# A change to a kernel

A Trainium2 kernel in raw Bass. Each change is traced through the code before it is run; then its result is given, and at the end why.

## The inputs

From the reference program:

~~~python
kernel_name = 'mk_macaron_d2_jaxref_r8_f25a0c'
~~~

The reference program's inputs, by name, type and shape:

~~~text
L0_attn_x: float32 [2, 1024, 128]
L0_attn_A_param: float32 [128]
L0_attn_B_vec: float32 [128]
L0_attn_C_vec: float32 [128]
L0_attn_D_vec: float32 [128]
L0_attn_W_proj: float32 [128, 128]
L0_attn_b_proj: float32 [128]
L0_attn_gamma: float32 [128]
L0_attn_beta: float32 [128]
L0_ffn_router_w: float32 [128, 16]
L0_ffn_router_b: float32 [16]
L0_ffn_gate_up_proj: float32 [16, 128, 256]
L0_ffn_gate_up_bias: float32 [16, 256]
L0_ffn_down_proj: float32 [16, 128, 128]
L0_ffn_down_bias: float32 [16, 128]
L1_attn_Wq: float32 [128, 128]
L1_attn_Wk: float32 [128, 128]
L1_attn_Wv: float32 [128, 128]
L1_attn_Wo: float32 [128, 128]
L1_attn_W_down_kv: float32 [128, 32]
L1_attn_W_up_k: float32 [32, 128]
L1_attn_W_up_v: float32 [32, 128]
L1_ffn_base_w: float32 [128, 128]
L1_ffn_base_b: float32 [128]
L1_ffn_gate_w: float32 [10, 128]
L1_ffn_lora_A: float32 [8, 16, 128]
L1_ffn_lora_B: float32 [8, 128, 16]
~~~

## The kernel

This version passes the check below. Parts that the changes do not touch are left out, as marked.

~~~python
import numpy as np
import concourse.bass as bass
from concourse import mybir
from contextlib import ExitStack
F32 = mybir.dt.float32
F32R = mybir.dt.float32r
ALU = mybir.AluOpType
ACT = mybir.ActivationFunctionType
AX = mybir.AxisListType
D = 128
NB, L = 2, 1024
T = NB * L
CH = 512
NC = T // CH
TPC = CH // 128
EPS = 1e-5
E0, TOP0 = 16, 4
E1, TOP1, TRUE1, RANK = 10, 2, 8, 16
LIMIT, ALPHA = 7.0, 1.702
GLU_AT_LIMIT = LIMIT / (1.0 + float(np.exp(-ALPHA * LIMIT)))
SENTINEL, TAKEN = 3.0e38, -3.0e38
LN_FFN0A, LN_SSM, LN_INNER, LN_FFN0B, LN_FFN1A, LN_ATTN, LN_FFN1B = range(7)
X_FFN0A, X_FFN0B, X_FFN1A, X_ATTN, X_FFN1B = range(5)
H, HD = 16, 8
LAT = 32
G4, HG = 4, 4
KB = L // 128
QC = L // CH
SCALE = float(np.float32(1.0) / (np.sqrt(np.float32(D)) + np.float32(1e-8)))
CLAMP = 1.0e4
# ... lines 31 to 36 stand in the diff
JOBS = 2 * NC * E0
UP_ON_ACT = (6, 24, 28, 38, 47, 59, 60, 70, 76, 86, 87, 92, 96, 104, 108)
BASE = {"in": (-14, -10, 2, 9), "ssm": (20, 34, 50, 66)}
STEPS = {
    "pe": {"in": {"take_in": 0, "t2": 4, "logits": 6, "scores": 10},
           "ssm": {"t1": 0, "t2": 4, "proj": 10, "inner_t1": 11, "inner_t2": 15, "b_t1": 20, "b_t2": 24, "logits": 30, "scores": 36}},
    "act": {"in": {"take_in": 0, "rows": 3, "hi": 5, "exp": 8, "out": 12},
           "ssm": {"rows": 3, "copy": 5, "gelu": 8, "inner_rows": 14, "scale": 16, "b_rows": 23, "hi": 25, "exp": 32, "out": 37}},
    "dve": {"in": {"stats": 0, "lo": 5, "pick": 6, "drop": 6, "total": 9, "share": 9},
           "ssm": {"stats": 0, "scan_in": 5, "scan": 6, "resid": 10, "inner_stats": 11, "b_stats": 20, "lo": 25, "pick": 30, "drop": 30, "total": 32, "share": 35}},
    "pool": {"in": {"norm": 1},
           "ssm": {"norm": 0, "y": 7, "gelu_lo": 9, "inner_norm": 12, "add": 16, "b_norm": 21}},
# ... lines 49 to 55 left out
FIRST_SLOT = min(BASE["in"])
LOOP_NORMS = [(BASE["in"][c], LN_FFN0A, c) for c in range(NC)] + \
             [(BASE["ssm"][c] + STEPS["dve"]["ssm"][name], n, c) for c in range(NC)
# ... lines 59 to 61 left out
STAGES = {
    "ffn1a": {"norm": 0, "t1": 0, "stats": 0, "rows": 1, "t2": 1, "hi": 2, "lo": 2, "logits": 2, "pick": 3,
              "drop": 3, "exp": 3, "total": 4, "share": 4, "scores": 4, "out": 5, "z": 5, "z_copy": 5, "zs": 5, "zs_hi": 6, "zs_lo": 6,
              "back": 6, "add": 7, "b_t1": 8, "b_stats": 8, "b_norm": 8, "b_rows": 9, "b_t2": 9, "b_hi": 10,
              "b_lo": 10},
    "ffn1b": {"norm": 0, "t1": 0, "stats": 0, "rows": 1, "t2": 1, "hi": 2, "lo": 2, "logits": 2, "pick": 3,
              "drop": 3, "exp": 3, "total": 4, "share": 4, "scores": 4, "out": 5, "z": 5, "z_copy": 5, "zs": 5, "zs_hi": 7, "zs_lo": 7,
              "back": 7, "add": 8, "turn": 9, "copy": 10},
}
ORDERS = {
    "ffn1a": {
        "pe": ["b_t1", "t1", "back", "z", "scores", "logits", "t2", "b_t2"],
        "act": ["zs_hi", "out", "z_copy", "hi", "rows", "exp", "b_hi", "b_rows"],
        "dve": ["add", "zs_lo", "total", "share", "pick", "drop", "lo", "zs", "stats", "b_lo", "b_stats"],
        "pool": ["b_norm", "norm"],
    },
    "ffn1b": {
        "pe": ["turn", "z", "back", "scores", "t1", "logits", "t2"],
        "act": ["copy", "zs_hi", "out", "hi", "rows", "exp", "z_copy"],
        "dve": ["add", "zs_lo", "total", "share", "pick", "drop", "lo", "zs", "stats"],
        "pool": ["norm"],
    },
}
def nth(group, c):
    return group * NC + c + 1
def norm_at(n, c):
    return NORMS.index((n, c))
def nth_hi(n, c):
# ... lines 90 to 95 stand in the diff
    ctx = ExitStack()
    with ctx:
        def sb(name, shape, dt=F32):
            return ctx.enter_context(nc.sbuf_tensor(name, shape, dt))
        def sem(name):
            return ctx.enter_context(nc.semaphore(name))
        x = sb("x", [D, T])
        x_tok = sb("x_tok", [128, T // 128, D])
# ... lines 104 to 112 left out
        early = sb("early", [128, 2, L])
        raw_s, pw = early[:, 0, :].rearrange("p (w d) -> p w d", d=D), early[:, 1, :]
# ... lines 115 to 122 left out
        sel0_all = sb("sel0", [128, E0, 128], F32R)
        sel0 = sel0_all[0:2 * E0]
        sel1 = sb("sel1", [2 * TRUE1, 128], F32R)
# ... lines 126 to 135 left out
        xt = sb("xt", [128, 2, TPC, D])
        logit = sb("logit", [128, 2, TPC, 20])
        logit1 = sb("logit1", [128, 2, TPC, 16])
        top8 = sb("top8", [128, 2, TPC, 8])
        taken = sb("taken", [128, 2, TPC, 20])
        shifted = sb("shifted", [128, 2, TPC, 16])
        expd = sb("expd", [128, 2, TPC, 16])
        picked = sb("picked", [128, 2, TPC, 16])
# ... lines 144 to 151 stand in the diff
        glu = sb("glu", [128, 2, CH])
        up = sb("up", [128, 2, CH])
        glu_s = sb("glu_s", [128, 2, CH])
        act = sb("act", [128, NACT, CH])
        act_parts = sb("act_parts", [128, 2 * NACT, CH], F32R)
        act_hi, act_lo = act_parts[:, 0:NACT, :], act_parts[:, NACT:2 * NACT, :]
        xn = raw_w[:, 0:2 * CH].rearrange("p (b t) -> p b t", b=2)
        xn_direct = raw_w[:, 2 * CH:4 * CH].rearrange("p (b t) -> p b t", b=2)
# ... lines 160 to 162 left out
        ssm_z = raw_w[:, 2 * T + 2 * CH:2 * T + 4 * CH].rearrange("p (b t) -> p b t", b=2)
        gelu = glu_s
        resid = sb("resid", [128, 2, CH])
        tmp = sb("tmp", [128, 2, CH])
        w_down = sb("w_down", [D, LAT])
        w_up = sb("w_up", [LAT, 2, D])
        gelu_parts = sb("gelu_parts", [128, 4, CH], F32R)
# ... lines 170 to 175 stand in the diff
        half_one = sb("half_one", [1, 1])
        w0_parts = [w[:].rearrange("p e w d -> p (e w d)").rearrange("p (n i t) -> p n i t", n=3, i=2)
                    for w in (w0_hi, w0_lo)]
        q_stack = [w0_parts[g // 2][:, g % 2] for g in range(G4)]
        k_stack = [w0_parts[0][:, 2], sel0_all[:].rearrange("p e m -> p (e m)").rearrange("p (i t) -> p i t", i=2),
                   w0_parts[1][:, 2], score_all[:].rearrange("p (i t) -> p i t", i=2)]
        q_hi = gelu_parts[:].rearrange("p (i c) t -> p i (c t)", i=2)
        q_lo = act_parts[:, 0:4, :].rearrange("p (i c) t -> p i (c t)", i=2)
        k_hi = early[:].bitcast(F32R)
# ... lines 185 to 188 left out
        def kv_f(c):
            return glu[:, c % 2, :]
# ... lines 191 to 194 left out
        def late_f(i):
            return glu[:, i % 2, :]
# ... lines 197 to 200 left out
        def squares(c):
            at = CH * (c % QC)
            return score_all[:, at:at + CH], score_all[:, L + at:L + at + CH]
# ... lines 204 to 214 left out
        gen_s, gen_pt, gen_decays = flat[:, 0:L], flat[:, L:2 * L], flat[:, 2 * L:4 * L - 128]
# ... lines 216 to 218 left out
        gen_decay = glu[:].rearrange("p a t -> p (a t)")
        gen_heads = tmp[:, 1, CH - HG * HD:]
        gen_unscale, gen_recip, gen_spare = gen_small[:, 0:1], gen_small[:, 1:2], gen_small[:, 2:3]
        bank = ctx.enter_context(nc.psum_tensor("bank", [128, 8, CH], F32))
        T1, T2, LG, ST = (0, 1), 2, 5, 7
        Z, EW, OUT1 = 6, 3, 4
        G, U, S, O = 0, 1, (2, 3), 4
        SIDE_T1, SIDE_T2, SIDE = 5, 6, 7
        names = """x_loaded0 x_loaded1 x_loaded2 x_loaded3
            squares_loaded half_scaled squares_hi_ready squares_ready w_loaded0 w_loaded1 w_loaded2 w_loaded3
            small_loaded out_stored
            ident_loaded consts_ready pads_ready x_ready x_in_ready x_ssm_ready tok_in t1_ready stats_step stats_ready eps_step
# ... lines 231 to 237 stand in the diff
            z_ready z_copied ew_ready zs_ready zs_hi_ready zs_lo_ready out1_ready fin_ready out_copied
            cast_loaded prep_loaded stack0_loaded stack1_loaded stack2_loaded stack3_loaded
            kv_ready q_ready q_sq_ready q_decayed k_decayed kv_copied lat_ready lat_copied k_ready v_ready k_sq_ready
            k_hi_ready k_lo_ready v_copied q_hi_ready q_lo_ready norms_ready maxes_ready tops_ready
            tops_row bound_step bound_ready sqrt_ready minus_c_ready flag_ready neg_ready
            q_raw k_raw group_done max_ready ao_ready ao_t_ready ao_hi_ready ao_lo_ready attn_out""".split()
        names += "scored fixed exped pv_done ot_copied ot_ready recip_ready normed".split()
# ... lines 245 to 256 left out
        def scores_bank(r):
            return SIDE if r < 2 else ST
        def side(engine, slot, chains, single={}):
            for name, at in SINGLE[engine].items():
                if at == slot:
                    single[name]()
            for chain in ("in", "ssm"):
                for c in range(NC):
                    for name, step in STEPS[engine][chain].items():
                        if BASE[chain][c] + step == slot:
                            chains[chain][name](c)
# ... lines 268 to 283 left out
            return u // (4 * KB) % G4, u // (2 * KB) % QC, i // 2 + i % 2 * (KB // 2), u % 2
        def fixes(u):
            g, qc, kb, hp = unit(u)
            return 2 * (CH // 128) * (u // (2 * KB)) + 2 * (kb % (CH // 128)) + hp + 1
        SLOTS = 4
        def stacks_in(g, b):
            return 16 * 2 * SLOTS * (b + (QC if g == 0 else 1))
        SMALL = [(raw_r[:, 0:E0], "router_w"), (raw_r[:, E0:E0 + E1], "gate_w"),
# ... lines 292 to 298 stand in the diff
            sp.dma_start(ident[:], io["ident"]).then_inc(s["ident_loaded"], 16)
            for c in range(NC):
                sp.dma_start(x_tok[:, TPC * c:TPC * (c + 1), :], x_rows[:, TPC * c:TPC * (c + 1), :])\
                  .then_inc(s[f"x_loaded{c}"], 16)
            per = E0 // 4
            raw = raw_w[:].rearrange("p (e w d) -> p e w d", e=E0, w=3)
            for g in range(4):
                es = slice(per * g, per * (g + 1))
                sp.dma_start(raw[:, es, 0:2, :], io["gate_up"][:, es]).then_inc(s[f"w_loaded{g}"], 16)
                sp.dma_start(raw[:, es, 2, :], io["down"][:, es]).then_inc(s[f"w_loaded{g}"], 16)
            sp.dma_start(raw_s, io["squares"]).then_inc(s["squares_loaded"], 16)
            for dst, name in LATER:
                sp.dma_start(dst, io[name]).then_inc(s["prep_loaded"], 16)
            def stack(g, to, part, slots, at):
                rows = slice(H * HD // G4 * g, H * HD // G4 * (g + 1))
# ... lines 314 to 320 stand in the diff
                sp.wait_ge(s["q_lo_ready"], 2 * c + 2)
                stack(0, q_stack[0], q_lo[:, :, place(c)], (2, 3), place(c))
                sp.wait_ge(s["k_hi_ready"], 2 * c + 2)
                stack(0, k_stack[0], k_hi[:, :, place(c)], (0, 2), place(c))
                sp.wait_ge(s["k_lo_ready"], 2 * c + 2)
                stack(0, k_stack[0], xn_parts[:, :, chunk(c)], (1, 3), place(c))
            def whole_stack(g, b):
                stack(g, q_stack[g], q_hi, (0, 1), slice(0, L))
                stack(g, q_stack[g], q_lo, (2, 3), slice(0, L))
                stack(g, k_stack[g], k_hi, (0, 2), slice(0, L))
                stack(g, k_stack[g], xn_parts[:, :, L * b:L * (b + 1)], (1, 3), slice(0, L))
            for g in range(1, G4):
                if g == G4 - 1:
                    sp.wait_ge(s["norms_ready"], NC)
                whole_stack(g, 0)
            for name in ("q_hi_ready", "q_lo_ready", "k_hi_ready", "k_lo_ready"):
                sp.wait_ge(s[name], 2 * NC)
            for g in range(G4):
                sp.wait_ge(s["group_done"], g + 1)
                whole_stack(g, 1)
            out_rows = io["out"].rearrange("(n p) d -> p n d", p=128)
            for c in range(NC):
                sp.wait_ge(s["out_copied"], c + 1)
                sp.dma_start(out_rows[:, TPC * c:TPC * (c + 1), :], x_tok[:, TPC * c:TPC * (c + 1), :])\
                  .then_inc(s["out_stored"], 16)
            sp.wait_ge(s["out_stored"], 16 * NC)
        @block.gpsimd
        def _(pool):
# ... lines 349 to 355 left out
            pool.memset(share_hl[:], 0.0)
            pool.memset(pw[:, 0:1], 1.0).then_inc(s["consts_ready"], 1)
            pool.wait_ge(s["pads_ready"], 1)
            for dst, name in ((sel0, "sel0"), (sel1, "sel1"), (same_head, "same_head")):
                pool.dma_start(dst[:], io[name]).then_inc(s["cast_loaded"], 16)
            def norm(n, c):
# ... lines 362 to 370 left out
                pool.tensor_scalar(minus_mean[:, k % 2, :], mean_var[:, k % 2, :, 0], -1.0, None, ALU.mult)\
# ... lines 372 to 374 left out
                pool.tensor_tensor(offset[:, k % 2, :], minus_mean[:, k % 2, :], rstd[:, k % 2, :], ALU.mult)\
                    .then_inc(s["offset_ready"], 1)
            def ssm_y_z(c):
                b = c % 2
                hi = L - 1 - c * CH % L
                back = pw[:, hi - CH + 1:hi + 1][:, ::-1]
                pool.wait_ge(s["scan_ready"], c + 1)
                pool.tensor_tensor(ssm_y[:, b, :], ssm_sum[:, b * CH:(b + 1) * CH], back, ALU.mult)\
# ... lines 383 to 404 left out
            def split_squares(half):
                at = slice(4 * half, 4 * (half + 1))
                pool.wait_ge(s["squares_hi_ready"], 1)
                pool.tensor_tensor(sq_lo[:, at, :], raw_s[:, at, :], sq_hi[:, at, :].bitcast(F32), ALU.subtract)\
                    .then_inc(s["squares_ready"], 1)
# ... lines 410 to 415 left out
            chains = {"in": {"norm": lambda c: norm(LN_FFN0A, c)},
                      "ssm": {"norm": lambda c: norm(LN_SSM, c), "y": ssm_y_z, "gelu_lo": ssm_lo,
# ... lines 418 to 423 left out
            for slot in range(FIRST_SLOT, JOBS):
                side("pool", slot, chains, single)
                if slot >= 0:
                    expert_lo(slot)
            skewed("ffn1a", "pool", {"norm": lambda c: norm(LN_FFN1A, c), "b_norm": lambda c: norm(LN_ATTN, c)})
            pool.wait_ge(s["bound_ready"], 1)
            pool.tensor_tensor(bound[:, :, 1], bound[:, :, 0], half_one[:, :].to_broadcast([1, NB]), ALU.pow)\
                .then_inc(s["sqrt_ready"], 1)
            def late_hi(i):
# ... lines 433 to 436 left out
                pool.tensor_scalar(part[:, side, place(c)], late_f(i), 1.0, None, ALU.mult).then_inc(s[done], 1)
# ... lines 438 to 443 left out
        def _(eng):
            for dst, name in SMALL:
                eng.dma_start(dst, io[name]).then_inc(s["small_loaded"], 16)
            def split_small():
                eng.wait_ge(s["small_loaded"], 16 * len(SMALL))
                eng.wait_ge(s["consts_ready"], 1)
                eng.activation(r_split[:, :, 0, :], raw_r[:].rearrange("p (r e) -> p r e", r=2), ACT.Copy)\
                   .then_inc(s["small_hi_ready"], 1)
                eng.activation(db_hi[:], raw_db[:], ACT.Copy).then_inc(s["small_hi_ready"], 1)
                eng.activation(ab[:, 0:1], vecs[:, 0:1], ACT.Exp, scale=-1.0).then_inc(s["small_hi_ready"], 1)
            def split_squares():
                eng.wait_ge(s["squares_loaded"], 16)
                eng.activation(raw_s[:, 1, :], raw_s[:, 1, :], ACT.Copy, scale=0.5).then_inc(s["half_scaled"], 1)
                eng.wait_ge(s["half_scaled"], 1)
                eng.activation(sq_hi[:], raw_s, ACT.Copy).then_inc(s["squares_hi_ready"], 1)
            def split_experts(g):
# ... lines 460 to 462 left out
                eng.activation(w0_hi[:, es], raw[:, es], ACT.Copy).then_inc(s["w0_hi_ready"], 1)
# ... lines 464 to 475 left out
            def take_in(c):
                eng.wait_ge(s["tok_in"], c + 1)
                eng.activation(x[:, chunk(c)], bank[:, SIDE_T1, :], ACT.Copy).then_inc(s["x_in_ready"], 1)
            def norm_hi(n, c):
# ... lines 480 to 482 left out
                if n == LN_SSM:
# ... lines 484 to 486 left out
                    eng.activation(xn_direct[:, c % 2, :], bank[:, t2_bank(n, c), :], ACT.Copy, scale=vecs[:, 3:4])
                eng.activation(dst, bank[:, t2_bank(n, c), :], ACT.Copy).then_inc(s["xn_hi_ready"], 1)
# ... lines 489 to 494 left out
            def router_exp(r, c):
                kr = r * NC + c
                eng.wait_ge(s["shift_ready"], kr + 1)
                ne = E0 if r < 2 else E1
                eng.activation(expd[:, kr % 2, :, 0:ne], shifted[:, kr % 2, :, 0:ne], ACT.Exp)\
                   .then_inc(s["exp_ready"], 1)
            def router_out(r, c):
# ... lines 502 to 515 stand in the diff
                    if j >= 2:
                        eng.wait_ge(s["act_ready"], j - 1)
                    eng.wait_ge(s["small_ready"], 1)
                    eng.activation(up[:, j % 2, :], bank[:, U, :], ACT.Identity,
                                   bias=b_up1[:, e:e + 1]).then_inc(s["up_ready"], 1)
            def expert_hi(j):
                eng.wait_ge(s["act_ready"], j + 1)
                if j >= NACT:
                    eng.wait_ge(s["down_done"], j - NACT + 1)
                eng.activation(act_hi[:, j % NACT, :], act[:, j % NACT, :], ACT.Copy).then_inc(s["hi_ready"], 1)
            def ssm_gelu(c):
# ... lines 527 to 533 left out
                eng.activation(gelu_hi[:, c % 2, :], gelu[:, c % 2, :], ACT.Copy).then_inc(s["gelu_hi_ready"], 1)
            def lora_z(r, c):
# ... lines 536 to 539 left out
                eng.activation(glu[:, k % 2, :], bank[:, Z, :], ACT.Copy).then_inc(s["z_copied"], 1)
            def lora_hi(r, c):
# ... lines 542 to 545 left out
                eng.activation(act_hi[:, k % 2, :], act[:, k % 2, :], ACT.Copy).then_inc(s["zs_hi_ready"], 1)
            def keys_values(c):
# ... lines 548 to 550 left out
                eng.activation(kv_f(c), bank[:, attn_banks(c)[1], :], ACT.Copy).then_inc(s["kv_copied"], 1)
# ... lines 552 to 559 left out
            def query_hi(c):
# ... lines 561 to 563 left out
                for i in range(2):
                    eng.activation(q_hi[:, i, place(c)], q_f[:, i, :], ACT.Copy).then_inc(s["q_hi_ready"], 1)
            def latents(c):
# ... lines 567 to 569 left out
                eng.activation(lat_f(c), bank[0:LAT, attn_banks(c)[2], :], ACT.Copy).then_inc(s["lat_copied"], 1)
# ... lines 571 to 573 left out
            def key_hi(c):
                if c == 0:
                    eng.wait_ge(s["y_ready"], NC)
                for i in range(2):
                    eng.wait_ge(s["k_decayed"], 2 * c + i + 1)
                    eng.activation(k_hi[:, i, place(c)], k_f[:, i, :], ACT.Copy).then_inc(s["k_hi_ready"], 1)
            def values_out(c):
                eng.wait_ge(s["v_ready"], c + 1)
                eng.activation(values[c // QC][:, TPC * (c % QC):TPC * (c % QC + 1), :, 0:HD],
                               bank[:, attn_banks(c)[1], :].rearrange("p (t h d) -> p t h d", t=TPC, h=H), ACT.Copy)\
# ... lines 584 to 624 left out
            def attn_heads(b):
                for c in range(QC * b, QC * (b + 1)):
                    eng.wait_ge(s["ao_t_ready"], c + 1)
                    eng.activation(xn_hi[:, chunk(c)], bank[:, heads_bank(c), :], ACT.Copy)\
                       .then_inc(s["ao_hi_ready"], 1)
            def attention():
                attn_rest()
                eng.wait_ge(s["neg_ready"], 1)
                eng.activation(minus_c[:], bank[:, BOUND, 0:NB], ACT.Copy).then_inc(s["minus_c_ready"], 1)
# ... lines 634 to 638 left out
                with eng.Else():
                    eng.dma_start(gen_decays, io["decay"]).then_inc(s["gen_table"], 16)
# ... lines 641 to 644 left out
            def attn_general(b):
                with eng.Fori(0, G4 * KB) as block_of_queries:
                    for j in range(HG):
# ... lines 648 to 652 left out
                        eng.activation(gen_pt, bank[:, 2:4, :].rearrange("p a q -> p (a q)"), ACT.Copy)\
# ... lines 654 to 659 left out
            def out_copy(c):
                eng.wait_ge(s["fin_ready"], c + 1)
                eng.activation(x_tok[:, TPC * c:TPC * (c + 1), :],
                               bank[:, T1[c % 2], :].rearrange("p (t d) -> p t d", d=D), ACT.Copy)\
                   .then_inc(s["out_copied"], 1)
            chains = {"in": {**routed_norm(LN_FFN0A, 0), "take_in": take_in},
                      "ssm": {**routed_norm(LN_FFN0B, 1), "rows": lambda c: norm_rows(LN_SSM, c),
# ... lines 667 to 672 left out
            for slot in range(FIRST_SLOT, JOBS + 1):
                if 0 <= slot < JOBS:
                    expert_glu(slot)
                if slot >= 1:
                    expert_hi(slot - 1)
                side("act", slot, chains, single)
# ... lines 679 to 683 left out
        def _(eng):
# ... lines 685 to 706 left out
            def router_pick(r, c):
                kr, b = r * NC + c, (r * NC + c) % 2
# ... lines 709 to 711 left out
                eng.wait_ge(s["logits_ready"], kr + 1)
                by_hi, by_lo = [bank[:, logits_bank(r), 0:TPC * 32].rearrange("p (t i e) -> p t i e", i=2, e=16)[:, :, i, 0:ne]
                                for i in range(2)]
                if moe:
                    eng.tensor_tensor(lg[:, b, :, 0:ne], by_lo, router_b[:, None, :].to_broadcast([128, TPC, E0]),
# ... lines 717 to 719 left out
                eng.wait_ge(s["logit_half"], kr + 1)
                eng.tensor_tensor(lg[:, b, :, 0:ne], lg[:, b, :, 0:ne], by_hi, ALU.add)\
                    .then_inc(s["logit_step"], 1)
                eng.wait_ge(s["logit_step"], kr + 1)
# ... lines 724 to 726 left out
            def router_drop(r, c):
                kr, b = r * NC + c, (r * NC + c) % 2
# ... lines 729 to 732 left out
                eng.wait_ge(s["top_step"], kr + 1)
# ... lines 734 to 737 left out
                eng.tensor_tensor(shifted[:, b, :, 0:ne], lg[:, b, :, 0:ne],
                                  top8[:, b, :, sent:sent + 1].to_broadcast([128, TPC, ne]), ALU.subtract)\
                    .then_inc(s["shift_ready"], 1)
            def router_total(r, c):
                kr, b = r * NC + c, (r * NC + c) % 2
                moe = r < 2
                ne = E0 if moe else TRUE1
                step = 3 * min(kr, 2 * NC) + 4 * max(kr - 2 * NC, 0)
                eng.wait_ge(s["exp_ready"], kr + 1)
                eng.wait_ge(s["taken_step"], kr + 1)
                eng.scalar_tensor_tensor(out=picked[:, b, :, 0:ne], in0=taken[:, b, :, 0:ne], scalar=TAKEN,
                                         in1=expd[:, b, :, 0:ne], op0=ALU.is_equal, op1=ALU.mult)\
# ... lines 750 to 762 left out
            def router_share(r, c):
                kr, b = r * NC + c, (r * NC + c) % 2
                moe = r < 2
                ne = E0 if moe else TRUE1
                eng.wait_ge(s["pick_step"], 3 * min(kr + 1, 2 * NC) + 4 * max(kr + 1 - 2 * NC, 0))
                if kr >= 2:
                    eng.wait_ge(s["score_psum_ready"], kr - 1)
                for dst in (share[:, b, :, 0:ne], share_hl[:, b, :, 0:ne].bitcast(F32R)):
                    ins = eng.scalar_tensor_tensor(out=dst, in0=picked[:, b, :, 0:ne],
                                                   scalar=0.5 if moe else 1.0,
                                                   in1=recip[:, b, :, None].to_broadcast([128, TPC, ne]),
                                                   op0=ALU.mult, op1=ALU.mult)
                ins.then_inc(s["share_step"], 1)
                eng.wait_ge(s["share_step"], kr + 1)
                eng.tensor_tensor(share_hl[:, b, :, ne:2 * ne].bitcast(F32R), share[:, b, :, 0:ne],
                                  share_hl[:, b, :, 0:ne], ALU.subtract).then_inc(s["share_ready"], 1)
# ... lines 779 to 784 left out
            def ssm_powers():
# ... lines 786 to 793 left out
                then(eng.tensor_tensor(ab[:, 3:4], vecs[:, 2:3], vecs[:, 1:2], ALU.mult))
                then(eng.tensor_scalar(ab[:, 4:5], vecs[:, 7:8], 0.5, None, ALU.mult))
                eng.tensor_tensor_scan(pw[:, 1:L], ab[:, 2:3].to_broadcast([128, L - 1]),
                                       zero1[:, 0:1].to_broadcast([128, L - 1]), 1.0, ALU.mult, ALU.add)\
# ... lines 798 to 804 left out
            def expert(j):
                e = j % E0
                if up_on_act(j):
                    eng.wait_ge(s["up_ready"], j + 1)
                    eng.tensor_scalar(up[:, j % 2, :], up[:, j % 2, :], 1.0 - LIMIT, None, ALU.max)\
                        .then_inc(s["up_clipped"], 1)
                else:
                    eng.wait_ge(s["u_ready"], j + 1)
# ... lines 813 to 821 stand in the diff
                if up_on_act(j):
                    eng.wait_ge(s["up_clipped"], UP_ON_ACT.index(j) + 1)
                if j >= NACT:
                    eng.wait_ge(s["lo_ready"], j - NACT + 1)
                eng.scalar_tensor_tensor(out=act[:, j % NACT, :], in0=up[:, j % 2, :], scalar=1.0 + LIMIT,
                                         in1=bank[:, S[j % 2], :], op0=ALU.min, op1=ALU.mult)\
                    .then_inc(s["act_ready"], 1)
            def add_out(p):
# ... lines 830 to 833 left out
            def ssm_scan_in(c):
                n = LN_SSM
                at = c * CH % L
# ... lines 837 to 839 left out
                eng.scalar_tensor_tensor(out=ssm_in[:, b * CH:(b + 1) * CH], in0=bank[:, t2_bank(n, c), :],
                                         scalar=ab[:, 3:4], in1=pw[:, at:at + CH], op0=ALU.mult, op1=ALU.mult)\
                    .then_inc(s["xn_ready"], 1)
            def ssm_scan(c):
                at = c * CH % L
# ... lines 845 to 848 left out
                first = 0.0 if at == 0 else ssm_sum[:, (1 - b) * CH + CH - 1:(1 - b) * CH + CH]
                eng.tensor_tensor_scan(ssm_sum[:, b * CH:(b + 1) * CH], ssm_in[:, b * CH:(b + 1) * CH],
                                       zero1[:, 0:1].to_broadcast([128, CH]), first, ALU.add, ALU.add)\
# ... lines 852 to 859 left out
            def lora_scaled(r, c):
# ... lines 861 to 865 left out
                eng.tensor_tensor(act[:, k % 2, :], glu[:, k % 2, :], bank[:, EW, :], ALU.mult)\
# ... lines 867 to 879 left out
                    .then_inc(s["x_ready"], 1)
            def routed_norm(n, r):
                return {"stats": lambda c: norm_stats(n, c), "lo": lambda c: norm_lo(n, c),
                        "pick": lambda c: router_pick(r, c), "drop": lambda c: router_drop(r, c),
                        "total": lambda c: router_total(r, c), "share": lambda c: router_share(r, c)}
            def lora(n, r):
                return {**routed_norm(n, r), "zs": lambda c: lora_scaled(r, c), "zs_lo": lambda c: lora_lo(r, c),
                        "add": lambda c: lora_out(r, c)}
# ... lines 888 to 894 stand in the diff
                        .then_inc(s["q_decayed"], 1)
            def query_lo(c):
                if c == 0:
                    eng.wait_ge(s["out1_ready"], NC)
                for i in range(2):
                    eng.wait_ge(s["q_hi_ready"], 2 * c + i + 1)
                    eng.tensor_tensor(q_lo[:, i, place(c)], q_f[:, i, :], q_hi[:, i, place(c)].bitcast(F32),
                                      ALU.subtract).then_inc(s["q_lo_ready"], 1)
            def key_decay(c):
                eng.wait_ge(s["k_sq_ready"], c + 1)
                for i in range(2):
                    eng.tensor_tensor(k_f[:, i, :], bank[:, attn_banks(c)[3], :], grow[:, i, place(c)], ALU.mult)\
# ... lines 907 to 943 left out
            def late_decay(i):
# ... lines 945 to 947 left out
                if i < 2 * QC:
                    eng.scalar_tensor_tensor(out=late_f(i), in0=raw_of(q_f, c), scalar=SCALE,
                                             in1=grow[:, 1 - side, place(c)], op0=ALU.mult, op1=ALU.mult)\
                        .then_inc(s["q_decayed"], 1)
                else:
                    eng.tensor_tensor(late_f(i), raw_of(k_f, c), grow[:, side, place(c)], ALU.mult)\
# ... lines 954 to 966 left out
            def attn_bound():
# ... lines 968 to 970 left out
                eng.tensor_tensor(tops[:, :, 2:3], tops[:, :, 0:1], tops[:, :, 1:2], ALU.mult)\
# ... lines 972 to 980 left out
            def attn_fast():
# ... lines 982 to 987 left out
                def normalize(n):
# ... lines 989 to 993 left out
                    at = KB * b + TPC * qc
                    place = x_tok[:, at:at + TPC, HG * HD * g:HG * HD * (g + 1)]
                    ins = eng.tensor_tensor(place.rearrange("p t (j d) -> p t j d", j=HG), rows[:, :, :, 0:HD],
                                            out_recip[:, :, :, None].to_broadcast([128, TPC, HG, HD]), ALU.mult)
                    ins.then_inc(s["normed"], 1)
                for u in range(NB * UNITS):
                    g, qc, kb, hp = unit(u)
                    if kb // (CH // 128) == qc:
                        i = kb % (CH // 128)
                        turned = fix[:, None, :].to_broadcast([128, 2, 128])
                        pair = bank[:, 2 * (u % 3):2 * (u % 3) + 2, 128 * i:128 * (i + 1)]
                        eng.wait_ge(s["scored"], u + 1)
                        eng.tensor_tensor(pair, pair, turned, ALU.mult)\
# ... lines 1007 to 1009 left out
                    i, at = (u - LATE_FIRST) // LATE_STEP, (u - LATE_FIRST) % LATE_STEP
                    if at == 0 and 1 <= i <= 4 * QC:
                        late_lo(i - 1)
                    if at == 0 and 0 <= i < 4 * QC:
# ... lines 1014 to 1021 left out
            def attn_general(b):
# ... lines 1023 to 1025 left out
                for g in range(G4):
                    with eng.Fori(0, KB) as qb:
                        eng.tensor_copy(gen_k, k_stack[g][:, 0, :].bitcast(F32))
                        eng.tensor_copy(gen_q, q_stack[g][:, 0, bass.ds(128 * qb, 128)].bitcast(F32))
                        eng.tensor_copy(gen_unscale, k_decay[:, 0, bass.ds(qb, 1)])
                        eng.tensor_copy(gen_decay, gen_decays[:, bass.ds(L - 128 - 128 * qb, L)])
                        eng.tensor_copy(gen_v, values[b][:, :, HG * g:HG * (g + 1), :])\
                            .then_inc(s["gen_staged"], 1)
                        for j in range(HG):
                            n = ((G4 * b + g) * KB + qb) * HG + j
                            eng.wait_ge(s["gen_scored"], n + 1)
                            eng.scalar_tensor_tensor(out=gen_s, in0=bank[:, 0:2, :].rearrange("p a q -> p (a q)"),
                                                     scalar=gen_unscale, in1=grow[:, 1, :],
                                                     op0=ALU.mult, op1=ALU.mult).then_inc(s["gen_unscaled"], 1)
# ... lines 1040 to 1043 left out
                            eng.tensor_tensor(gen_s, gen_s, gen_decay, ALU.mult)\
# ... lines 1045 to 1048 left out
                            eng.tensor_scalar(tops[:, b, 1:2], tops[:, b, 0:1], -1.0, None, ALU.mult)\
# ... lines 1050 to 1053 left out
                            eng.tensor_scalar(gen_heads[:, HD * j:HD * (j + 1)], bank[:, 4, 0:HD], gen_recip,
                                              None, ALU.mult).then_inc(s["gen_out"], 1)
# ... lines 1056 to 1089 left out
            eng.memset(sel0_all[:].bitcast(F32), 0.0)
            eng.memset(score_all[:].bitcast(F32), 0.0).then_inc(s["pads_ready"], 1)
            eng.wait_ge(s["consts_ready"], 1)
            chains = {"in": routed_norm(LN_FFN0A, 0),
                      "ssm": {**routed_norm(LN_FFN0B, 1), "stats": lambda c: norm_stats(LN_SSM, c),
# ... lines 1095 to 1099 left out
            for slot in range(FIRST_SLOT, JOBS + 2):
                if 0 <= slot < JOBS:
                    expert(slot)
                if slot > E0 and slot % E0 == 1:
                    add_out(slot // E0 - 1)
                side("dve", slot, chains, single)
# ... lines 1106 to 1110 left out
        def _(pe):
# ... lines 1112 to 1122 left out
            def norm_in(n, c, version):
# ... lines 1124 to 1128 left out
                else:
                    pe.wait_ge(s["x_ready"], nth(version, c))
# ... lines 1131 to 1151 left out
            def router_logits(r, n, c):
                kr = r * NC + c
# ... lines 1154 to 1156 left out
                if kr >= 1:
                    pe.wait_ge(s["logit_step"], kr)
                if r < 2:
                    side_free("logits", kr)
                for t in range(TPC):
                    at = slice(c * CH + 128 * t, c * CH + 128 * (t + 1))
                    out = bank[:, logits_bank(r), 32 * t:32 * (t + 1)]
                    pe.matmul(out, xn_hi[:, at], weights, start=True, stop=False)
                    last = pe.matmul(out, xn_lo[:, at], weights, start=False, stop=True)
# ... lines 1166 to 1172 stand in the diff
                if r < 2:
                    side_free("scores", kr)
                for t in range(TPC):
                    last = pe.transpose(bank[0:nr, scores_bank(r), 128 * t:128 * (t + 1)], share_hl[:, kr % 2, t, 0:nr], ident[:])
                last.then_inc(s["score_psum_ready"], 1)
            side_uses = sorted([(BASE["in"][c] + STEPS["pe"]["in"][name], c, name, c)
                                for c in range(NC) for name in ("logits", "scores")] +
                               [(BASE["ssm"][c] + STEPS["pe"]["ssm"][name], c, name, c if name == "proj" else NC + c)
                                for c in range(NC) for name in ("proj", "logits", "scores")])
            side_uses = [use[2:] for use in side_uses]
            side_read = {"logits": "logit_step", "scores": "score_ready", "proj": "resid_ready"}
            def side_free(name, i):
                at = side_uses.index((name, i))
                if at >= 1:
                    before, nth_before = side_uses[at - 1]
                    pe.wait_ge(s[side_read[before]], nth_before + 1)
            def expert_in(j):
                e, c, f = j % E0, j // E0 % NC, j // E0 // NC
                at = chunk(c)
# ... lines 1192 to 1196 left out
                    else:
                        pe.wait_ge(s["w0_lo_ready_late"], 3 * (e // 4 - 1))
                if j >= 1:
                    pe.wait_ge(s["glu_ready"], j)
                split_matmul(bank[:, G, :], w0_hi[:, e, 0, :], w0_lo[:, e, 0, :],
                             xn_hi[:, at], xn_lo[:, at], True, True).then_inc(s["g_ready"], 1)
                if j >= 1:
# ... lines 1204 to 1221 stand in the diff
                pe.matmul(out, w0_hi[:, e, 2, :], act_hi[:, slot, :], start=False, stop=False)
                pe.matmul(out, w0_lo[:, e, 2, :], act_hi[:, slot, :], start=False, stop=False)
                pe.wait_ge(s["lo_ready"], j + 1)
                last = pe.matmul(out, w0_hi[:, e, 2, :], act_lo[:, slot, :], start=False, stop=e == E0 - 1)
                last.then_inc(s["down_done"], 1)
            def ssm_proj(c):
                pe.wait_ge(s["squares_ready"], 2)
# ... lines 1229 to 1232 left out
            def lora_front(r, c):
                k = (r - 2) * NC + c
                at = chunk(c)
                if k >= 1:
                    pe.wait_ge(s["z_copied"], k)
                split_matmul(bank[:, Z, :], sq_hi[:, 2, :], sq_lo[:, 2, :], xn_hi[:, at], xn_lo[:, at],
# ... lines 1239 to 1241 left out
                pe.wait_ge(s["score_ready"], nth(r, c))
                pe.matmul(bank[:, EW, :], sel1[:], score_t[0:2 * TRUE1, at], start=True, stop=True)\
                  .then_inc(s["ew_ready"], 1)
            def lora_back(r, c):
                k = (r - 2) * NC + c
                at = chunk(c)
                if c >= 1:
                    pe.wait_ge(s["x_ready"], nth(X_FFN1A if r == 2 else X_FFN1B, c - 1))
                split_matmul(bank[:, OUT1, :], sq_hi[:, 1, :], sq_lo[:, 1, :], xn_hi[:, at], xn_lo[:, at],
# ... lines 1251 to 1254 left out
            def routed_norm(n, r, version):
                return {"t1": lambda c: norm_in(n, c, version), "t2": lambda c: norm_out(n, c),
                        "logits": lambda c: router_logits(r, n, c), "scores": lambda c: router_scores(r, c)}
# ... lines 1258 to 1260 left out
            def keys_values(c):
                at, out = chunk(c), bank[:, attn_banks(c)[1], :]
                pe.wait_ge(s["xn_ready"], nth_hi(LN_ATTN, c))
                if c == 0:
                    pe.wait_ge(s["x_ready"], nth(X_FFN1A, NC - 1))
# ... lines 1266 to 1268 left out
                    pe.wait_ge(s["v_copied"], c - 1)
                split_matmul(out, sq_hi[:, WK, :], sq_lo[:, WK, :], xn_hi[:, at], xn_lo[:, at], True, False)
                split_matmul(out, sq_hi[:, WV, :], sq_lo[:, WV, :], xn_hi[:, at], xn_lo[:, at], False, True)\
                    .then_inc(s["kv_ready"], 1)
            def queries(c):
                at = chunk(c)
                if c >= 2:
                    pe.wait_ge(s["maxes_ready"], c - 1)
# ... lines 1277 to 1283 stand in the diff
            def keys(c):
                pe.wait_ge(s["lat_copied"], c + 1)
                pe.matmul(bank[:, attn_banks(c)[3], :], w_up[:, 0, :], lat_f(c), start=True, stop=True)\
                  .then_inc(s["k_ready"], 1)
            def values_in(c):
                for t in range(TPC):
                    last = pe.matmul(bank[:, attn_banks(c)[1], 128 * t:128 * (t + 1)],
                                     lat_f(c)[:, 128 * t:128 * (t + 1)], w_up[:, 1, :], start=True, stop=True)
# ... lines 1292 to 1340 left out
            def attn_fast():
                def scores(u):
# ... lines 1343 to 1379 left out
                for t in range(steps + 2):
                    if t < steps:
                        scores(2 * t)
                    if t >= 2:
                        weigh(t - 2)
                    if t < steps:
                        scores(2 * t + 1)
# ... lines 1387 to 1436 left out
            chains = {"in": {**routed_norm(LN_FFN0A, 0, None), "take_in": take_in},
                      "ssm": {**routed_norm(LN_FFN0B, 1, None), "t1": lambda c: norm_in(LN_SSM, c, X_FFN0A),
# ... lines 1439 to 1443 left out
            for slot in range(FIRST_SLOT, JOBS + 2):
                if slot == 0:
                    pe.wait_ge(s["cast_loaded"], 48)
                    pe.wait_ge(s["pads_ready"], 1)
                if 0 <= slot < JOBS:
                    expert_in(slot)
                if slot >= 2:
                    expert_down(slot - 2)
                side("pe", slot, chains)
# ... lines 1453 to 1455 left out
            def turn_back(c):
                pe.wait_ge(s["x_ready"], nth(X_FFN1B, c))
                if c >= 2:
                    pe.wait_ge(s["out_copied"], c - 1)
                for t in range(TPC):
                    at = slice(c * CH + 128 * t, c * CH + 128 * (t + 1))
                    last = pe.transpose(bank[:, T1[c % 2], 128 * t:128 * (t + 1)], x[:, at], ident[:])
                last.then_inc(s["fin_ready"], 1)
            skewed("ffn1b", "pe", {**lora(LN_FFN1B, 3, X_ATTN), "turn": turn_back})
def position_tables():
    t = np.arange(L, dtype=np.float64)
    side = np.array([-1.0, 1.0])
    grow = np.exp(-DECAY * side[:, None] * (t - L // 2))
    p, q = np.arange(128)[:, None], np.arange(128)[None, :]
    row = np.arange(128)
    tables = {
        "grow": np.broadcast_to(grow[None], (128, 2, L)),
        "k_decay": grow.reshape(2, KB, 128).transpose(2, 0, 1),
        "fix": np.exp(-2 * DECAY * np.maximum(p - q, 0)),
        "decay": np.exp(-DECAY * np.abs(np.arange(128)[:, None] - (np.arange(2 * L - 128) - (L - 128))[None, :])),
# ... lines 1476 to 1478 left out
def kernel(**inputs):
# ... lines 1480 to 1486 left out
    host = {
# ... lines 1488 to 1498 left out
        "squares": np.stack([a["L0_attn_W_proj"].T, a["L1_ffn_base_w"].T,
                             a["L1_ffn_lora_A"].reshape(TRUE1 * RANK, D).T,
                             a["L1_ffn_lora_B"].transpose(0, 2, 1).reshape(TRUE1 * RANK, D),
# ... lines 1502 to 1508 left out
        "sel1": (np.arange(2 * TRUE1)[:, None] % TRUE1 == m128 // RANK).astype(np.float32),
    }
    nc = bacc.Bacc("TRN2", target_bir_lowering=False, num_devices=1)
    arrays, io = {}, {}
    for name, v in host.items():
        v = np.ascontiguousarray(v)
        arrays[f"in_{name}"] = v
        io[name] = nc.dram_tensor(f"in_{name}", v.shape, mybir.dt.from_np(v.dtype), kind="ExternalInput").ap()
    io["out"] = nc.dram_tensor("out_0", (T, D), F32, kind="ExternalOutput").ap()
    build(nc, io)
    result = run_bass_kernel_spmd(nc, [arrays], core_ids=[0])
    return result.results[0]["out_0"].reshape(NB, L, D)
~~~

## The check

Each version is built for the chip and then run in the instruction-level simulator with its race detector on. The run must end, and the outputs must be finite and agree with the reference within bounds. A version can fail by a data race, a semaphore race, a deadlock, NaN or inf, wrong values, a read of memory that it has not written, or a refusal by the build. The simulator fills memory that was never written with NaN and refuses most reads of bytes that still belong to an earlier tile.

## Change 1, to the kernel above

~~~diff
--- before.py
+++ after.py
@@ -31,6 +31,7 @@
 DECAY = 0.01 * 0.01
 VW = HD + 1
 NP = 4
+SPREAD_AHEAD = 5
 LATE_FIRST, LATE_STEP = 33, 8
 SAFE_BOUND = 40.0
 WQ, WK, WV, WO = 4, 5, 6, 7
@@ -90,6 +91,8 @@
     return sum(m != LN_INNER for m, _ in NORMS[:norm_at(n, c) + 1])
 def nth_t1(n, c):
     return norm_at(n, c) + 1 - NC
+def spread_by_pe(j):
+    return j < E0
 def up_on_act(j):
     return j in UP_ON_ACT
 def build(nc, io):
@@ -144,8 +147,8 @@
         denom = sb("denom", [128, 2, TPC])
         denom1 = sb("denom1", [128, 2, TPC])
         recip = sb("recip", [128, 2, TPC])
-        share = sb("share", [128, 2, TPC, 16])
-        share_hl = sb("share_hl", [128, 2, TPC, 2 * E0])
+        share_hl = sb("share_hl", [128, 2, TPC, 3 * E0])
+        share = share_hl[:, :, :, 2 * E0:3 * E0]
         score_all = sb("score_t", [128, T], F32R)
         score_t = score_all[0:2 * E0]
         NACT = 3
@@ -170,6 +173,10 @@
         gelu_hi, gelu_lo = gelu_parts[:, 0:2, :], gelu_parts[:, 2:4, :]
         same_head = sb("same_head", [128, 128], F32R)
         grow = sb("grow", [128, 2, L])
+        grow_parts = grow[:].rearrange("p i (h t) -> p (i h) t", t=CH)
+        spread = [grow_parts[:, 0, :], grow_parts[:, 1, :], grow_parts[:, 2, :], early[:, 0, 0:CH], early[:, 0, CH:L]]
+        score_f = grow_parts[2 * E0:3 * E0, 3, :]
+        scores_out = nc.dram_tensor("scores", (2, NC, E0, CH), F32, kind="Internal").ap()
         k_decay = sb("k_decay", [128, 2, KB])
         fix = sb("fix", [128, 128])
         minus_one = sb("minus_one", [1, 128])
@@ -231,7 +238,7 @@
             rstd_ready offset_ready normalized inner_scaled t2_ready xn_hi_ready xn_ready w0_hi_ready w0_lo_ready w0_lo_ready_late
             small_hi_ready small_ready prep_step ab_ready
             logits_ready logit_half logit_step top_step taken_step shift_ready exp_ready pick_step
-            share_step share_ready score_psum_ready score_ready
+            share_step share_ready score_psum_ready score_ready score_f_ready scores_stored spread_loaded
             g_ready u_ready s_ready glu_ready up_ready glu_s_ready up_clipped act_ready hi_ready lo_ready
             down_done
             ssm_step scan_ready y_ready gelu_ready gelu_hi_ready gelu_lo_ready proj_ready resid_ready
@@ -292,7 +299,7 @@
                  (router_b[:], "router_b"), (raw_db[0:E0, :], "down_bias"), (raw_db[E0:2 * E0, :], "down_bias"),
                  (b_gate[:], "b_gate"), (b_up[:], "b_up"), (vecs[:], "vecs")]
         LATER = [(w_down[:], "w_down"), (w_up[:], "w_up"),
-                 (grow[:], "grow"), (k_decay[:], "k_decay"), (fix[:], "fix")]
+                 (k_decay[:], "k_decay"), (fix[:], "fix")]
         @block.sync
         def _(sp):
             x_rows = io["x"].rearrange("(n p) d -> p n d", p=128)
@@ -314,7 +321,28 @@
                 for slot in slots:
                     sp.dma_start(to[slot:128:SLOTS, :, at].bitcast(F32), part[rows].bitcast(F32))\
                       .then_inc(s[f"stack{g}_loaded"], 16)
+            def store_scores(r, c):
+                sp.wait_ge(s["score_f_ready"], r * NC + c)
+                sp.dma_start(scores_out[r, c], score_f).then_inc(s["scores_stored"], 16)
+            def spread_score(j):
+                e, c, f = j % E0, j // E0 % NC, j // E0 // NC
+                if e == 0:
+                    sp.wait_ge(s["scores_stored"], 16 * (f * NC + c))
+                if j == E0:
+                    sp.wait_ge(s["squares_ready"], 2)
+                if j >= E0 + len(spread):
+                    sp.wait_ge(s["glu_s_ready"], j - len(spread) + 1)
+                sp.dma_start(spread[j % len(spread)], scores_out[f, c, e][None, :].to_broadcast([128, CH]))\
+                  .then_inc(s["spread_loaded"], 16)
+            for slot in range(FIRST_SLOT, JOBS):
+                for chain, r in (("in", 0), ("ssm", 1)):
+                    for c in range(NC):
+                        if BASE[chain][c] + STEPS["act"][chain]["out"] + 1 == slot and r * NC + c >= 1:
+                            store_scores(r, c)
+                if not spread_by_pe(slot + SPREAD_AHEAD) and slot + SPREAD_AHEAD < JOBS:
+                    spread_score(slot + SPREAD_AHEAD)
             sp.wait_ge(s["down_done"], JOBS)
+            sp.dma_start(grow[:], io["grow"]).then_inc(s["prep_loaded"], 16)
             for c in range(QC):
                 sp.wait_ge(s["q_hi_ready"], 2 * c + 2)
                 stack(0, q_stack[0], q_hi[:, :, place(c)], (0, 1), place(c))
@@ -502,14 +530,24 @@
                 kr = r * NC + c
                 nr = 2 * E0 if r < 2 else 2 * TRUE1
                 eng.wait_ge(s["score_psum_ready"], kr + 1)
+                if r < 2 and kr >= 1:
+                    if kr >= 2:
+                        eng.wait_ge(s["scores_stored"], 16 * (kr - 1))
+                    eng.activation(score_f, bank[nr:nr + E0, scores_bank(r), :], ACT.Copy)\
+                       .then_inc(s["score_f_ready"], 1)
                 eng.activation(score_t[0:nr, chunk(c)], bank[0:nr, scores_bank(r), :], ACT.Copy)\
                    .then_inc(s["score_ready"], 1)
             def expert_glu(j):
                 e = j % E0
                 eng.wait_ge(s["g_ready"], j + 1)
-                if j >= 2:
-                    eng.wait_ge(s["glu_s_ready"], j - 1)
-                eng.activation(glu[:, j % 2, :], bank[:, G, :], ACT.Gelu_apprx_sigmoid,
+                if spread_by_pe(j):
+                    if j >= 2:
+                        eng.wait_ge(s["glu_s_ready"], j - 1)
+                    out = glu[:, j % 2, :]
+                else:
+                    eng.wait_ge(s["act_ready"], j - 1)
+                    out = bank[:, S[j % 2], :]
+                eng.activation(out, bank[:, G, :], ACT.Gelu_apprx_sigmoid,
                                bias=b_gate[:, e:e + 1]).then_inc(s["glu_ready"], 1)
                 if up_on_act(j):
                     eng.wait_ge(s["u_ready"], j + 1)
@@ -813,9 +851,14 @@
                     eng.tensor_scalar(up[:, j % 2, :], bank[:, U, :], b_up1[:, e:e + 1], 1.0 - LIMIT,
                                       ALU.add, ALU.max).then_inc(s["up_ready"], 1)
                 eng.wait_ge(s["glu_ready"], j + 1)
-                eng.wait_ge(s["s_ready"], j + 1)
-                eng.scalar_tensor_tensor(out=bank[:, S[j % 2], :], in0=glu[:, j % 2, :], scalar=GLU_AT_LIMIT,
-                                         in1=bank[:, S[j % 2], :], op0=ALU.min, op1=ALU.mult)\
+                if spread_by_pe(j):
+                    eng.wait_ge(s["s_ready"], j + 1)
+                    gated, weight = glu[:, j % 2, :], bank[:, S[j % 2], :]
+                else:
+                    eng.wait_ge(s["spread_loaded"], 16 * (j - E0 + 1))
+                    gated, weight = bank[:, S[j % 2], :], spread[j % len(spread)]
+                eng.scalar_tensor_tensor(out=bank[:, S[j % 2], :], in0=gated, scalar=GLU_AT_LIMIT,
+                                         in1=weight, op0=ALU.min, op1=ALU.mult)\
                     .then_inc(s["glu_s_ready"], 1)
                 eng.wait_ge(s["glu_s_ready"], j + 1)
                 eng.wait_ge(s["up_ready"], j + 1)
@@ -888,7 +931,7 @@
             def query_decay(c):
                 eng.wait_ge(s["q_ready"], c + 1)
                 if c == 0:
-                    eng.wait_ge(s["prep_loaded"], 16 * len(LATER))
+                    eng.wait_ge(s["prep_loaded"], 16 * (len(LATER) + 1))
                 for i in range(2):
                     eng.scalar_tensor_tensor(out=q_f[:, i, :], in0=bank[:, attn_banks(c)[0], :], scalar=SCALE,
                                              in1=grow[:, 1 - i, place(c)], op0=ALU.mult, op1=ALU.mult)\
@@ -1166,7 +1209,7 @@
                 last.then_inc(s["logits_ready"], 1)
             def router_scores(r, c):
                 kr = r * NC + c
-                nr = 2 * E0 if r < 2 else 2 * TRUE1
+                nr = 3 * E0 if r < 2 else 2 * TRUE1
                 pe.wait_ge(s["share_ready"], kr + 1)
                 if kr >= 1:
                     pe.wait_ge(s["score_ready"], kr)
@@ -1204,18 +1247,20 @@
                     pe.wait_ge(s["up_ready"], j)
                 split_matmul(bank[:, U, :], w0_hi[:, e, 1, :], w0_lo[:, e, 1, :],
                              xn_hi[:, at], xn_lo[:, at], True, True).then_inc(s["u_ready"], 1)
-                if j >= 2:
-                    pe.wait_ge(s["act_ready"], j - 1)
-                if e == 0:
-                    pe.wait_ge(s["score_ready"], nth(f, c))
-                pe.matmul(bank[:, S[j % 2], :], sel0_all[:, e, :], score_all[:, at], start=True, stop=True)\
-                  .then_inc(s["s_ready"], 1)
+                if spread_by_pe(j):
+                    if j >= 2:
+                        pe.wait_ge(s["act_ready"], j - 1)
+                    if e == 0:
+                        pe.wait_ge(s["score_ready"], nth(f, c))
+                    pe.matmul(bank[:, S[j % 2], :], sel0_all[:, e, :], score_all[:, at], start=True, stop=True)\
+                      .then_inc(s["s_ready"], 1)
             def expert_down(j):
                 e, c, slot = j % E0, j // E0 % NC, j % NACT
                 out = bank[:, O, :]
                 if e == 0:
                     if j >= E0:
                         pe.wait_ge(s["x_ready"], j // E0)
+                    pe.wait_ge(s["score_ready"], j // E0 + 1)
                     pe.matmul(out, db_hi[:], score_t[:, chunk(c)], start=True, stop=False)
                     pe.matmul(out, db_lo[:], score_t[:, chunk(c)], start=False, stop=False)
                 pe.wait_ge(s["hi_ready"], j + 1)
@@ -1277,7 +1322,7 @@
                 split_matmul(bank[:, attn_banks(c)[0], :], sq_hi[:, WQ, :], sq_lo[:, WQ, :], xn_hi[:, at], xn_lo[:, at],
                              True, True).then_inc(s["q_ready"], 1)
             def latents(c):
-                pe.wait_ge(s["prep_loaded"], 16 * len(LATER))
+                pe.wait_ge(s["prep_loaded"], 16 * (len(LATER) + 1))
                 pe.wait_ge(s["kv_copied"], c + 1)
                 pe.matmul(bank[0:LAT, attn_banks(c)[2], :], w_down[:], kv_f(c), start=True, stop=True)\
                   .then_inc(s["lat_ready"], 1)
~~~

### Trace

**Step 1, hunks in order.**
- `SPREAD_AHEAD = 5`, and `spread_by_pe(j)`, true for j < 16.
- `share` becomes columns 32:48 of `share_hl`, which widens from 32 to 48 columns.
- `spread` is five [128, 512] buffers: three quarters of `grow` and the two halves of `early[:, 0]`. `score_f` is partitions 32:48 of the fourth quarter of `grow`. `scores_out` is internal DRAM.
- New semaphores are `score_f_ready`, `scores_stored` and `spread_loaded`.
- `grow` leaves `LATER`, so that list has 4 entries.
- SP gains `store_scores`, `spread_score`, a slot loop and a late load of `grow`.
- ACT `router_out` gains a copy to `score_f`. `expert_glu` writes bank S[j%2] for j >= 16.
- DVE `expert` takes its weight from `spread` for j >= 16.
- The `prep_loaded` waits become `16 * (len(LATER) + 1)`.
- PE transposes 48 columns for r < 2, skips the S matmul for j >= 16, and `expert_down` waits on `score_ready`.

**Step 2, share.** For r < 2, DVE writes 32:48 (`share`), 0:16 (hi) and 16:32 (the difference), all disjoint. The third write waits `share_step` and raises `share_ready`, on which PE waits. All 48 columns read by PE are thus written. Reuse by parity waits `score_psum_ready` kr-1, which follows the wider transpose. For r >= 2, columns 0:16 hold the pair and `share` holds 32:40. Closed.

**Step 3, score_f.** `bank[32:48, 7]` goes to SBUF partitions 32:48: a legal start, and 16 partitions on both sides. ACT's second copy raises `score_ready`; ACT is strict FIFO, so PE's next use of bank 7 through `side_read` follows both reads. For kr = 1..7, `score_f_ready` reaches kr. The copy for kr=2 waits `scores_stored` 16, and kr=7 waits 96. Only one store is in flight, so that semaphore is unambiguous.

**Step 4, can the SP loop deadlock?** ACT "out" slots plus 1 give -1 (kr 0, skipped), 3, 15, 22, then 58, 72, 88, 104. The first spread of each chunk is issued at 11, 27, 43, 59, 75, 91, 107. Each store therefore comes before the spread that needs it. At slot 57, j=62 waits `glu_s_ready` 58, meaning job 57 done, and the store at 58 needs ACT slot 57. By then jobs 58..62 already have their loads issued, so no cycle appears. One place stays open: `if j == E0` waits `squares_ready` 2. Pool raises it from a slot in `SINGLE`, whose placement is left out. `ssm_proj` needs it by slot 30, while this load feeds job 16. The printed lines do not decide it.

**Step 5, buffers of spread.** `early[:, 0]` is `raw_s`; its last readers are Pool's two subtractions, which raise `squares_ready` to 2, and these follow ACT's `sq_hi` copy. `pw` is `early[:, 1]`, untouched. Reuse: j=21 waits `glu_s_ready` 17, meaning job 16, the previous user of buffer 1 (16%5 = 21%5 = 1), was read. Middle, j=64: waits 60, job 59, and 59%5 = 64%5 = 4. Last, j=127: waits 123, job 122, both buffer 2. Write-after-read is closed.

**Step 6, S banks.** For j=16, ACT waits `act_ready` 15, meaning job 14 read S[0]. Job 15 still uses S[1] from PE. For j=18, the wait is 17, job 16 done. DVE takes one PSUM input (`gated`) and one SBUF input, so the instruction is legal. In the expert loop PE no longer writes S after j=15, so its removed `act_ready` wait has nothing left to protect. The removed `score_ready` wait is restored in `expert_down`, with values 1 to 8.

**Step 7, grow.** SP loads it after `down_done` 128, so every spread was read. The last store had landed, because j=112 waited `scores_stored` 112. DVE and PE wait for 5 × 16 = 80, the full total of `prep_loaded`. Closed.

**Step 8, spread_loaded.** Every load raises this one semaphore by 16, and DVE waits `16 * (j - E0 + 1)`. How many loads are in flight? Slots 11 to 14 issue j=16, 17, 18 and 19. After the waits of j=16, the only conditional wait is for `j >= 21`, and no store falls in those slots, so nothing separates the four. j=20 follows the store at slot 15. For j=21 onward, the buffer wait permits five outstanding loads.

Job 16's wait is `spread_loaded` >= 16. Is it met only by load 16? The destination [128, 512] has 128 as its slowest dimension, and so has the broadcast source, so 16 engines each post +1. The Trainium skill, on DMA bandwidth and descriptors, says completion is not FIFO per issuing engine, and that with two DMAs in flight on one semaphore a wait for 16·(k+1) can pass before DMA k has landed. For instance, 12 increments from load 16 and 4 from load 17 make 16, with four engines' partitions of buffer 1 not yet written. Issue on the one SP queue does not close this.

Does another line order it? DVE has only the `spread_loaded` wait before reading `spread[1]`; `glu_ready` comes from ACT and says nothing of the DMA. SP never waits on `spread_loaded` between loads. The same holds for job 17 at 32 with loads 18 and 19 outstanding, and for j=64 with 65 to 68. Only the last wait, 16 × 112, names the full total.

The passing code's printed waits contrast with this: `x_loaded0..3` and `w_loaded0..3` are split per piece, while `small_loaded`, `cast_loaded` and `prep_loaded` are waited for at full totals.

**Step 9, remaining operands.** `scores_out[f, c, e][None, :]` broadcast over 128 is a repeated source, which is allowed. DRAM reads at e == 0 wait for the matching store, and later e follow on SP. Space shrinks slightly: `share` gives up 16 columns and `share_hl` gains 16, while the other buffers are views.

**Step 10, weighing.** The shared `spread_loaded` is the fault: from job 16 onward, a wait that increments of different loads can meet. The resulting stale read of a spread buffer is the same fault seen from the data side, but the ambiguous wait comes first. The unseen slot of `squares_ready` is only a possibility. A semaphore race is expected to be reported; a pass would need the simulator to treat loads of one queue as finishing in order.

Verdict before the run: it fails with a semaphore race (chance of passing: 17 in 100).

### Result

The version failed with a semaphore race.

~~~text
SemaphoreRace: DVE (I-3603) waits for semaphore $153 spread_loaded >= 16, which can be met by SP (I-74) (incremented it to 16) and also by SP (I-80) (incremented it to 80): on hardware the wait may pass after either.
~~~

## Trying a fix

Step 8 found this fault. DVE's wait for `spread_loaded` >= 16 belongs to job 16; SP's I-74 and I-80 are its own load and job 20's, the fifth. Each of the five buffers needs its own semaphore, counted per reuse, which keeps `SPREAD_AHEAD` loads in flight.

~~~diff
--- before.py
+++ after.py
@@ -239,5 +239,6 @@
             small_hi_ready small_ready prep_step ab_ready
             logits_ready logit_half logit_step top_step taken_step shift_ready exp_ready pick_step
-            share_step share_ready score_psum_ready score_ready score_f_ready scores_stored spread_loaded
+            share_step share_ready score_psum_ready score_ready score_f_ready scores_stored
+            spread_loaded0 spread_loaded1 spread_loaded2 spread_loaded3 spread_loaded4
             g_ready u_ready s_ready glu_ready up_ready glu_s_ready up_clipped act_ready hi_ready lo_ready
             down_done
@@ -334,5 +335,5 @@
                     sp.wait_ge(s["glu_s_ready"], j - len(spread) + 1)
                 sp.dma_start(spread[j % len(spread)], scores_out[f, c, e][None, :].to_broadcast([128, CH]))\
-                  .then_inc(s["spread_loaded"], 16)
+                  .then_inc(s[f"spread_loaded{j % len(spread)}"], 16)
             for slot in range(FIRST_SLOT, JOBS):
                 for chain, r in (("in", 0), ("ssm", 1)):
@@ -856,5 +857,5 @@
                     gated, weight = glu[:, j % 2, :], bank[:, S[j % 2], :]
                 else:
-                    eng.wait_ge(s["spread_loaded"], 16 * (j - E0 + 1))
+                    eng.wait_ge(s[f"spread_loaded{j % len(spread)}"], 16 * ((j - E0) // len(spread) + 1))
                     gated, weight = bank[:, S[j % 2], :], spread[j % len(spread)]
                 eng.scalar_tensor_tensor(out=bank[:, S[j % 2], :], in0=gated, scalar=GLU_AT_LIMIT,
~~~

Jobs 16 to 20 each wait for 16 on a different semaphore; job 21 waits for 32 on buffer 1's. Its load follows `glu_s_ready` 17, hence job 16's wait, so no second load competes on a semaphore. Four more semaphores are needed, and the left-out names make the total uncertain, though the core's 256 likely suffice, even with some of them reserved. A later fault hidden by this early stop remains possible, but the traced bank, store and `grow` orders hold. Chance of passing: 85 in 100.

The patched version passed the check.

The pass confirms that one semaphore per buffer satisfies the race detector, and that no later fault stops this run; the patched version was not run on a chip. The patch cures the fault. It gives up no overlap and adds no wait; its price is four more semaphores. The forecast's "256 likely suffice" rested on left-out names, and the build now bears out that the semaphores suffice. Its three hunks were tested only together.

## Why change 1 failed

The rule is in the Trainium skill's DMA page: engines finish independently, each posts +1, and increments of two DMAs sharing a semaphore can fill a count before the earlier one has landed. Among such DMA increments, a later one that the wait does not count is harmless only when it is ordered after the wait or after the increments counted. Before the change PE's matmul supplied the weight, under `s_ready`. On a chip. That page reports stale partitions on trn2 in such a case; this kernel was not run there.

The trace in hindsight. The verdict was right. Step 8 decided it: one semaphore, several loads, a wait below the full total. It counted only four loads in flight before job 21, remarking "j=20 follows the store at slot 15"; that store waits only for `score_f_ready`, not for a spread load, and the message's 80 shows that the fifth load counts too.

Step 9 is false in "Space shrinks slightly": `share` gives up 16 columns and `share_hl` goes from 32 to 48, so the total is unchanged.

Step 4's open doubt, the slot of `squares_ready`, rested on left-out lines. The patched version keeps that wait and ends its run, so it is settled for the check.

To carry over. When a change streams DMA loads into a ring of buffers, check for each wait that every increment it does not count is ordered after the wait, or after the increments that it counts; issue order on one queue does not make the loads land in order.
